# A change to a kernel

A Trainium2 kernel in raw Bass. Each change is traced through the code before it is run; then its result is given, and at the end why.

## The inputs

From the reference program:

~~~python
kernel_name = 'mk_cond_seq_d4_seqx_r2_b2d2cf'
~~~

The reference program's inputs, by name, type and shape:

~~~text
x: float32 [16, 512, 512]
condB_dt: float32 [16]
itok_B_34_63: int32 [16]
fside_Bx16xSxS_0: float32 [16, 16, 512, 512]
itok_B_0_15: int32 [16]
condB_theta: float32 [16]
condB_phi: float32 [16]
mask_Bx1xSxS_bk0: bool [16, 1, 512, 512]
L0_cond_A_grid: float32 [2, 512, 512]
L0_cond_B_grid: float32 [3, 512, 512]
L1_cond_W_ada: float32 [512, 1024]
L1_cond_b_ada: float32 [1024]
L1_cond_Wq: float32 [512, 512]
L1_cond_bq: float32 [512]
L1_cond_Wk: float32 [512, 512]
L1_cond_bk: float32 [512]
L1_cond_Wv: float32 [512, 512]
L1_cond_bv: float32 [512]
L1_cond_Wo: float32 [512, 512]
L1_cond_bo: float32 [512]
L1_cond_W1: float32 [512, 2048]
L1_cond_b1: float32 [2048]
L1_cond_W2: float32 [2048, 512]
L1_cond_b2: float32 [512]
L1_cond_g2: float32 [512]
L1_cond_beta2: float32 [512]
L2_cond_down_W: float32 [128, 512]
L2_cond_down_b: float32 [128]
L2_cond_up_W: float32 [512, 128]
L2_cond_up_b: float32 [512]
L2_cond_expert_W: float32 [16, 128, 128]
L2_cond_expert_b: float32 [16, 128]
L2_cond_domain_emb: float32 [16, 128]
L2_cond_ln_gamma: float32 [512]
L2_cond_ln_beta: float32 [512]
~~~

## The kernel

This version passes the check below. Parts that the changes do not touch are left out, as marked.

~~~python
from contextlib import ExitStack
import numpy as np
import concourse.bass as bass
from concourse import mybir
F32 = mybir.dt.float32
F32R = mybir.dt.float32r
BF16 = mybir.dt.bfloat16
U8 = mybir.dt.uint8
I32 = mybir.dt.int32
ALU = mybir.AluOpType
ACT = mybir.ActivationFunctionType
P = 128
B, S, D = 16, 512, 512
NH, DH = 16, 32
FF = 2048
A, E = 128, 16
TB = S // P
KB = D // P
G = NH * DH // P
HG = P // DH
NF = FF // P
EPS = 1e-5
QSCALE = float(DH) ** -0.5
MASKED = -3.0e38
MIN_START = 1.0e30
MAGIC = 12582912.0
# ... lines 27 to 38 stand in the diff
        self.eng, self.sem, self.base, self.n = eng, sem, base, 0
    def mark(self, ins):
        ins.then_inc(self.sem, 1)
        self.n += 1
    def sync(self):
        self.eng.wait_ge(self.sem, self.base + self.n)
    def __call__(self, ins):
        self.mark(ins)
        self.sync()
# ... lines 48 to 72 left out
def field_step(nc, x, A_grid, B_grid, dt, x1):
    R = S // P
    with ExitStack() as ctx:
        sb = lambda name, shape, t=F32: ctx.enter_context(nc.sbuf_tensor(name, shape, t))
        sem = lambda name: ctx.enter_context(nc.semaphore(name))
# ... lines 78 to 92 left out
        dve_step = sem("dve_step")
# ... lines 94 to 96 left out
        STEPS = 24
# ... lines 98 to 172 left out
def field_edges(nc, x, A_grid, B_grid, dt, x1):
    NE = 4
    with ExitStack() as ctx:
        sb = lambda name, shape, t=F32: ctx.enter_context(nc.sbuf_tensor(name, shape, t))
        sem = lambda name: ctx.enter_context(nc.semaphore(name))
# ... lines 178 to 183 left out
        with nc.Block() as block:
            @block.sync
            def _(sp):
                count = 0
# ... lines 188 to 239 left out
def prepare(nc, keep, step_id, domain, theta, phi, W_ada, b_ada, down_W, up_W, expert_W, expert_b, emb,
            freqs, lane, ada_rows, sel_rows, sel_turned):
    ident = keep["ident"]
    with ExitStack() as ctx:
        sb = lambda name, shape, t=F32: ctx.enter_context(nc.sbuf_tensor(name, shape, t))
        sem = lambda name: ctx.enter_context(nc.semaphore(name))
        bank = [ctx.enter_context(nc.psum_tensor(f"prep_bank{i}", [P, 512], F32)) for i in range(4)]
# ... lines 247 to 261 left out
        turn = sb("turn", [P, 2, B])
# ... lines 263 to 400 left out
def layers(nc, keep, x1, mask, bias, ada_rows, sel_turned, Wq, bq, Wk, bk, Wv, bv, Wo, bo, W1, b1, W2, b2, g2, beta2,
           down_b, up_b, gamma, beta, out):
    ident, scal, down, up_T = keep["ident"], keep["scal"], (keep["down_hi"], keep["down_lo"]), keep["up_T"]
    with ExitStack() as ctx:
        sb = lambda name, shape, t=F32: ctx.enter_context(nc.sbuf_tensor(name, shape, t))
        sem = lambda name: ctx.enter_context(nc.semaphore(name))
        bank = [ctx.enter_context(nc.psum_tensor(f"bank{i}", [P, 512], F32)) for i in range(8)]
        proj, score, turned, context, turns = bank[0:2], bank[2:4], bank[4:6], bank[6], bank[6:8]
        ff_sum = bank[2:6]
        col = {n: sb(f"{n}_col", [P, w]) for n, w in (("bq", G), ("bk", G), ("bv", G), ("b1", NF), ("g2", KB), ("beta2", KB), ("down_b", 1))}
        row = {n: sb(f"{n}_row", [P, D]) for n in ("bo", "b2", "up_b", "gamma", "beta")}
        minus_half = sb("minus_half", [P, TB])
        scale_row, shift_row = sb("scale_row", [P, D]), sb("shift_row", [P, D])
# ... lines 414 to 420 stand in the diff
        stats, agg, fence = sb("stats", [P, TB, 6]), sb("agg", [P, TB, 2]), sb("fence", [P, 8])
        var, rstd = sb("var", [P, TB]), sb("rstd", [P, TB])
        V = sb("V", [P, TB, D])
        Vg = sb("Vg", [P, HG, TB, DH])
        wide = sb("wide", [P, 2, 512])
        parts = sb("parts", [P, 4, 512], F32R)
        stack = sb("stack", [P, HG, 2, 512], F32R)
        prob = [sb(f"prob{j}", [P, TB, S]) for j in range(HG)]
        low, total, inv = (sb(n, [P, 16]) for n in ("low", "total", "inv"))
        probT = sb("probT", [P, TB, S])
        ctxT = sb("ctxT", [P, G, S])
        gel = sb("gel", [P, 2, 512])
# ... lines 433 to 436 left out
        consts_in, half_set = sem("consts_in"), sem("half_set")
        x_in, ada_in, mask_in, sel_in = sem("x_in"), sem("ada_in"), sem("mask_in"), sem("sel_in")
        raw_in = [sem(f"raw_in{s}") for s in range(4)]
        bias_in = [[sem(f"bias_in{j}_{h}") for h in range(2)] for j in range(HG)]
        stack_in = [sem(f"stack_in{j}") for j in range(HG)]
# ... lines 442 to 449 stand in the diff
        v_copied, vg_copied = sem("v_copied"), sem("vg_copied")
        qk_hi, qk_lo = sem("qk_hi"), sem("qk_lo")
        bias_masked, score_full, scored, exped, inverted, normed = (sem(n) for n in ("bias_masked", "score_full", "scored", "exped", "inverted", "normed"))
        probT_full, probT_copied, pv_done, ctx_copied = (sem(n) for n in ("probT_full", "probT_copied", "pv_done", "ctx_copied"))
        ctx_hi, ctx_lo = sem("ctx_hi"), sem("ctx_lo")
        z2_ready, res_biased, geled, g_hi, g_lo, ff2_done = (sem(n) for n in ("z2_ready", "res_biased", "geled", "g_hi", "g_lo", "ff2_done"))
        y_ready, y_biased, hid_wide, hid_ready, mixed, out_ready = (sem(n) for n in ("y_ready", "y_biased", "hid_wide", "hid_ready", "mixed", "out_ready"))
        rows_of = lambda t, b: t[bass.ds(b, 1)].rearrange("o (t p) c -> p (o t) c", p=P)
        bcast = lambda t: t[:].unsqueeze(1).to_broadcast([P, TB, D])
        weight = lambda s, h: w[s][:, h, :].rearrange("p (k n) -> p k n", k=8)
        def chunk_item(b, i, c):
            i, c = (i + 1, c - 4) if c >= 4 else (i, c)
            s = (c + 2) % 4
            return s, ITEMS[s] * b + F_ITEM[s] + i
# ... lines 464 to 470 stand in the diff
                for signal in stack_in:
                    sp.sem_inc(signal, 64)
                for n, src, wd in (("bq", bq, G), ("bk", bk, G), ("bv", bv, G), ("b1", b1, NF), ("g2", g2, KB), ("beta2", beta2, KB), ("down_b", down_b, 1)):
                    sp.dma_start(col[n][:], src.rearrange("(k p) -> p k", p=P), allow_slow_non_contiguous=True).then_inc(consts_in, 16)
                for n, src in (("bo", bo), ("b2", b2), ("up_b", up_b), ("gamma", gamma), ("beta", beta)):
                    sp.dma_start(row[n][:], src.partition_broadcast(P)).then_inc(consts_in, 16)
                def load_weight(s, count, first, second):
                    sp.wait_ge(w_hi[s], count + START)
                    sp.wait_ge(w_lo[s], count + START)
                    for dst, src in (first, second):
# ... lines 481 to 489 stand in the diff
                    src = bias[bass.ds(b, 1), bass.ds(HG * g + j, 1)].rearrange("o h (t p) k -> p (o h t) k", p=P)
                    for h in range(2):
                        sp.dma_start(prob[j][:, 2 * h:2 * h + 2, :], src[:, 2 * h:2 * h + 2, :]).then_inc(bias_in[j][h], 16)
                def load_stack(b, g, j):
                    for quad, (q, step) in enumerate(((0, 2), (1, 1), (0, 3), (1, 2))):
                        sp.dma_start(stack[DH * quad:DH * (quad + 1), j, :, :].bitcast(F32),
                                     parts[DH * j:DH * (j + 1), q:q + step + 1:step, :].bitcast(F32)).then_inc(stack_in[j], 16)
                def group(b, g):
                    n = 4 * b + g
                    sp.wait_ge(probT_full, 16 * n + 4 + START)
                    load_bias(b, g + 1, 0)
                    sp.wait_ge(qk_hi, 2 * n + 4)
                    sp.wait_ge(qk_lo, 2 * n + 4)
                    for j in range(HG):
                        if j == 3:
                            sp.wait_ge(probT_full, 16 * n + 8 + START)
                            load_bias(b, g + 1, 1)
                        if j:
                            sp.wait_ge(score_full, 16 * n + 4 * j + 4)
                        load_stack(b, g + 1, j)
                    for j in (2, 3):
                        sp.wait_ge(probT_full, 16 * n + 4 * j + 4 + START)
                        load_bias(b, g + 1, j)
# ... lines 513 to 555 stand in the diff
                pool.wait_ge(half_set, 1)
                pool.wait_ge(consts_in, 16 * 12)
                def split_lo(s, count):
                    pool.wait_ge(w_hi[s], count + 1 + START)
                    pool.tensor_tensor(w[s][:, 1, :], w_raw[s], w[s][:, 0, :].bitcast(F32), ALU.subtract).then_inc(w_lo[s], 1)
# ... lines 561 to 594 stand in the diff
                    split_lo(*chunk_item(b, 0, 2))
# ... lines 596 to 607 stand in the diff
                    act.wait_ge(raw_in[s], 32 * (count + 1))
                    act.activation(w[s][:, 0, :], w_raw[s], ACT.Copy).then_inc(w_hi[s], 1)
                def turn_hi_from(b, n, src, k):
                    act.activation(xT[0][:, k, :], src, ACT.Copy).then_inc(turn_hi, 1)
# ... lines 612 to 616 left out
                def group(b, g, first, last):
                    n = 4 * b + g
                    for i in range(16):
                        m = 16 * n + i
                        act.wait_ge(probT_full, m + 1 + START)
                        act.wait_ge(pv_done, (64 * b if first and i < 4 else m - 3) + START)
                        act.activation(probT[:, i % 4, :], turned[i % 2][:], ACT.Copy).then_inc(probT_copied, 1)
# ... lines 624 to 657 stand in the diff
                        exp(b, 64 * b + m, m)
                    group(b, 0, True, False)
                    with act.Fori(1, G - 1) as g:
                        group(b, g, False, False)
                    group(b, G - 1, False, True)
                    for g in range(G):
                        if g == 0:
                            act.wait_ge(ctx_copied, NH * b + NH + START)
                        act.activation(xT[0][:, g, :], ctxT[:, g, :], ACT.Copy).then_inc(ctx_hi, 1)
                    act.wait_ge(score_full, 64 * (b + 1))
                    for c in range(2):
                        split_hi(*chunk_item(b, 0, c))
                    act.wait_ge(proj_full[1], FILLS * b + FILL_O + 2 + START)
# ... lines 671 to 674 left out
                    def chunk(i, c, last):
                        f, s = 4 * i + c, c % 2
                        act.wait_ge(proj_read[s], FILLS * b + FILL_F + 2 * i + c // 2 + 1 + START)
                        act.wait_ge(g_lo, NF * b + f - 1 + START)
                        act.activation(gel[:, s, :], wide[:, s, :], ACT.Gelu_apprx_sigmoid).then_inc(geled, 1)
                        act.wait_ge(geled, NF * b + f + 1)
                        act.wait_ge(ff2_done, NF * b + f - 1 + START)
                        act.activation(parts[:, 2 * s, :], gel[:, s, :], ACT.Copy).then_inc(g_hi, 1)
                        if not (last and c):
                            act.wait_ge(ff2_done, NF * b + f + START)
                            split_hi(*chunk_item(b, i, c + 3))
                    with act.Fori(0, NF // 4 - 1) as i:
                        for c in range(4):
# ... lines 688 to 698 stand in the diff
            @block.tensor
            def _(t):
                def split_product(dst, stat, mov, ks, start, stop):
                    n, count = 0, 3 * len(ks)
                    for k in ks:
                        for hs, hm in ((0, 0), (0, 1), (1, 0)):
                            mm = t.matmul(dst, stat(hs, k), mov(hm, k), start=start and n == 0, stop=stop and n == count - 1)
# ... lines 706 to 729 stand in the diff
                    if qb == 0:
                        t.wait_ge(stack_in[j], 64 * (4 * b + g + 1) + 64)
                    t.matmul(score[mm % 2][:], stack[:, j, 0, qb * P:(qb + 1) * P], stack[:, j, 1, :], start=True, stop=True) \
                        .then_inc(score_full, 1)
                def pv(b, m, mm, vals):
# ... lines 735 to 739 left out
                    t.matmul(context[DH * j:DH * (j + 1), :], Vg[:, j, kb, :], probT[:, kb, :], start=kb == 0, stop=kb == TB - 1,
                             tile_position=(0, DH * j)).then_inc(pv_done, 1)
                def group(b, g, first, last):
                    n = 4 * b + g
                    for i in range(16):
# ... lines 745 to 749 left out
                        for q in range(TB):
                            mm = t.transpose(turned[i % 2][:, q * P:(q + 1) * P], prob[j][:, q, kb * P:(kb + 1) * P], ident[:])
                        mm.then_inc(probT_full, 1)
# ... lines 753 to 772 stand in the diff
                    with t.Fori(1, G - 1) as g:
                        group(b, g, False, False)
                    group(b, G - 1, False, True)
                    for mm in (14, 15):
                        pv(b, 64 * b + 48 + mm, mm, None)
                    t.wait_ge(ctx_hi, G * b + G)
# ... lines 779 to 785 stand in the diff
                    t.wait_ge(turn_lo, TURNS * b + 2 * KB + START)
                    def ff1(i, c):
                        s, count = chunk_item(b, i, c)
                        t.wait_ge(w_lo[s], count + 1 + START)
                        t.wait_ge(proj_read[c % 2], FILLS * b + FILL_F + 2 * i + c // 2 + START)
                        split_product(proj[c % 2][:], lambda h, k: weight(s, h)[:, k, :], lambda h, k: xT[h][:, k, :], range(KB), True, True) \
                            .then_inc(proj_full[c % 2], 1)
                    def ff2(i, c, start, stop):
                        s, _ = chunk_item(b, i, c)
                        t.wait_ge(g_lo, NF * b + 4 * i + c + 1 + START)
                        for q in range(TB):
                            mm = split_product(ff_sum[q][:], lambda h, _: parts[:, 2 * (c % 2) + h, q * P:(q + 1) * P],
                                               lambda h, _: w[s][:, h, 512:1024], range(1), start, stop)
                        mm.then_inc(ff2_done, 1)
# ... lines 800 to 803 left out
                    with t.Fori(1, NF // 4) as i:
# ... lines 805 to 809 left out
                    ff2(NF // 4 - 1, 3, False, True)
                    t.wait_ge(y_ready, b + 1)
                    for k in range(KB):
                        turn(b, 2 * KB + k, tok, k)
# ... lines 814 to 852 stand in the diff
                    else:
                        ins = v.tensor_scalar(wide[:, 0, :], proj[0][:], bias_col, QSCALE, ALU.add, ALU.mult)
                    ins.then_inc(proj_read[c], 1)
                def qk_lo_part(b, g, c):
                    v.wait_ge(qk_hi, 8 * b + 2 * g + c + 1)
                    v.tensor_tensor(parts[:, 2 * c + 1, :], wide[:, c, :], parts[:, 2 * c, :].bitcast(F32), ALU.subtract).then_inc(qk_lo, 1)
# ... lines 859 to 865 left out
                def await_scores(n, i):
                    v.wait_ge(score_full, 16 * n + i + 1)
                    if i % 2 == 0:
                        v.wait_ge(bias_masked, 8 * n + i // 2 + 1 + START)
# ... lines 870 to 881 left out
                def group(b, g, first, last):
                    n = 4 * b + g
                    for i in range(16):
# ... lines 885 to 894 left out
                            take_context(b, g if i > 2 else g - 1, (i - 6) // 4 % 4)
                        if i == 3:
                            copy_v(b, g, 3, 16 * n)
# ... lines 898 to 925 stand in the diff
                        copy_v(b, 0, j, 64 * b)
                    for i in range(6):
                        await_scores(4 * b, i)
# ... lines 929 to 935 left out
                    with v.Fori(1, G - 1) as g:
                        group(b, g, False, False)
                    group(b, G - 1, False, True)
                    take_context(b, G - 1, 3)
                    for g in range(G):
# ... lines 941 to 969 stand in the diff
                        ins = v.tensor_tensor(tok[:, q, :], ff_sum[q][:], res[:, q, :], ALU.add)
                    ins.then_inc(y_ready, 1)
                    for k in range(KB):
                        turn_lo_part(b, 2 * KB + k, k, turns[k % 2][:])
                    v.wait_ge(proj_full[0], FILLS * b + FILL_L2 + 1 + START)
# ... lines 975 to 992 stand in the diff
                    sines = tok[:].rearrange("p t (q c) -> p (t q) c", c=4)
                    for h in range(2):
                        link.mark(v.tensor_scalar(sines[:, :, 2 * h:2 * h + 2], quads[:, :, 2 * h:2 * h + 2], cur[:, 4 + 2 * h:5 + 2 * h], None, ALU.mult))
                    link.sync()
                    for h in range(2):
                        for c in range(2):
                            a, o = 2 * h + c, 2 * h + 1 - c
                            ins = v.scalar_tensor_tensor(quads[:, :, a], quads[:, :, a], cur[:, 3 + 2 * h:4 + 2 * h], sines[:, :, o],
                                                         ALU.mult, ALU.add if c == 0 else ALU.subtract)
                            if a < 3:
                                link.mark(ins)
                    ins.then_inc(out_ready, 1)
                    link.sync()
                    assert link.n == STEPS, link.n
def program(nc, x, dt, step_id, bias, domain, theta, phi, mask, A_grid, B_grid, W_ada, b_ada, Wq, bq, Wk, bk, Wv, bv,
            Wo, bo, W1, b1, W2, b2, g2, beta2, down_W, down_b, up_W, up_b, expert_W, expert_b, emb, gamma, beta,
            freqs, lane, identity, out):
    x1 = nc.dram_tensor("x1", [B, S, D], F32).ap()
    ada_rows = nc.dram_tensor("ada_rows", [B, 2 * D], F32).ap()
# ... lines 1012 to 1016 left out
        sb = lambda name, shape, t=F32: ctx.enter_context(nc.sbuf_tensor(name, shape, t))
# ... lines 1018 to 1059 left out
~~~

## The check

Each version is built for the chip and then run in the instruction-level simulator with its race detector on. The run must end, and the outputs must be finite and agree with the reference within bounds. A version can fail by a data race, a semaphore race, a deadlock, NaN or inf, wrong values, a read of memory that it has not written, or a refusal by the build. The simulator fills memory that was never written with NaN and refuses most reads of bytes that still belong to an earlier tile. The race detector takes semaphore waits and drains, with what follows from them, as order. Queue order serves between TensorE's matmuls and transposes, except in the row-tile case below; on another engine it does not order a compute instruction's write after an earlier compute instruction's read, whatever the distance. It also counts as data races, when nothing orders them, two engines on one PSUM bank and 32-partition quadrant, reads included; two matmuls from different row tiles of one tiling mode into one bank and quadrant; and two Pool instructions in which different Q7 cores both read or both write the same 16 partitions, the cores being counted from each operand's start partition. A wait on an engine's compute instruction covers its earlier compute instructions. Most reads of SBUF or PSUM bytes last written under another tensor's name are refused, padding included.

## Change 1, to the kernel above

~~~diff
--- before.py
+++ after.py
@@ -27,12 +27,13 @@
 PI = float(np.pi)
 TWO_PI = (6.28125, 0.0019340515136718750, 1.2556659146713e-06)
 FILLS = 19
-FILL_V, FILL_QK, FILL_O, FILL_F, FILL_L2, FILL_UP = 0, 2, 6, 8, 16, 17
-ITEMS = (10, 6, 4, 4)
-W0_V, W0_QK, W0_O = 0, 1, 5
+FILL_QK0, FILL_V, FILL_QK, FILL_O, FILL_F, FILL_L2, FILL_UP = 0, 1, 2, 6, 8, 16, 17
+ITEMS = (9, 6, 5, 4)
+W0_V, W0_QK, W0_O = 0, 0, 4
 W1_V, W1_O = 0, 1
-F_ITEM = (6, 2, 0, 0)
-START = 2
+W2_QK0 = 0
+F_ITEM = (5, 2, 1, 0)
+START = 4
 TURNS = 12
 class Link:
     def __init__(self, eng, sem, base=0):
@@ -414,7 +415,7 @@
         mask8, mask_add = sb("mask8", [P, TB, S], U8), sb("mask_add", [P, TB, S], BF16)
         sel_T = sb("sel_T", [A, A])
         cur = sb("cur", [P, 8])
-        tok_in = sb("tok_in", [P, TB, D])
+        xin = sb("xin", [P, TB, D])
         tok = sb("tok", [P, TB, D])
         res = sb("res", [P, TB, D])
         xT = [sb(f"xT{h}", [P, KB, S], F32R) for h in range(2)]
@@ -442,8 +443,8 @@
         out_done = sem("out_done")
         dve_step = sem("dve_step")
         var_ready, rstd_ready = sem("var_ready"), sem("rstd_ready")
-        x_used, tok_ready, mask_ready = sem("x_used"), sem("tok_ready"), sem("mask_ready")
-        tok_biased = sem("tok_biased")
+        tok_ready, mask_ready = sem("tok_ready"), sem("mask_ready")
+        xin_biased = sem("xin_biased")
         w_hi, w_lo = [sem(f"w_hi{s}") for s in range(4)], [sem(f"w_lo{s}") for s in range(4)]
         turn_full, turn_hi, turn_lo, turn_wide = sem("turn_full"), sem("turn_hi"), sem("turn_lo"), sem("turn_wide")
         proj_full, proj_read = [sem(f"proj_full{s}") for s in range(2)], [sem(f"proj_read{s}") for s in range(2)]
@@ -464,7 +465,7 @@
         with nc.Block() as block:
             @block.sync
             def _(sp):
-                for signal in (*w_hi, *w_lo, *proj_full, *proj_read, probT_full, x_used, tok_ready, mask_ready, mixed, ff2_done,
+                for signal in (*w_hi, *w_lo, *proj_full, *proj_read, probT_full, tok_ready, mask_ready, mixed, ff2_done,
                                vg_copied, pv_done, g_lo, turn_lo, scored, probT_copied, ctx_copied, bias_masked, out_ready):
                     sp.sem_inc(signal, START)
                 sp.sem_inc(out_done, 16)
@@ -481,9 +482,9 @@
                         sp.dma_start(dst, src).then_inc(raw_in[s], 16)
                 raw = lambda s, h: w_raw[s][:, 512 * h:512 * h + 512]
                 blocks = lambda s, h: raw(s, h).rearrange("p (k n) -> p k n", k=4)
-                def load_qk(b, g):
-                    load_weight(0, ITEMS[0] * b + W0_QK + g, *(
-                        (blocks(0, h), t[:, bass.ds(P * g, P)].rearrange("(k p) n -> p k n", p=P)) for h, t in ((0, Wq), (1, Wk))))
+                def load_qk(s, count, g):
+                    load_weight(s, count, *(
+                        (blocks(s, h), t[:, bass.ds(P * g, P)].rearrange("(k p) n -> p k n", p=P)) for h, t in ((0, Wq), (1, Wk))))
                 def load_rows(s, count, t, k):
                     load_weight(s, count, *((raw(s, h), t[P * (k + h):P * (k + h + 1), :]) for h in range(2)))
                 def load_bias(b, g, j):
@@ -513,43 +514,50 @@
                 def load_chunk(s, count, f):
                     load_weight(s, count, (blocks(s, 0), W1[:, bass.ds(P * f, P)].rearrange("(k p) n -> p k n", p=P)),
                                 (raw(s, 1), W2[bass.ds(P * f, P), :]))
-                with sp.Fori(0, B) as b:
-                    sp.wait_ge(probT_full, 64 * b + START)
-                    for j in range(2):
-                        load_bias(b, 0, j)
-                    sp.wait_ge(x_used, b + START)
-                    sp.dma_start(tok_in[:], rows_of(x1, b)).then_inc(x_in, 16)
-                    sp.wait_ge(tok_ready, b + START)
-                    sp.dma_start(scale_row[:], ada_rows[bass.ds(b, 1), 0:D].rearrange("o c -> (o c)").partition_broadcast(P)).then_inc(ada_in, 16)
-                    sp.dma_start(shift_row[:], ada_rows[bass.ds(b, 1), D:2 * D].rearrange("o c -> (o c)").partition_broadcast(P)).then_inc(ada_in, 16)
+                def load_input(b, batch):
+                    sp.dma_start(xin[:], rows_of(x1, batch)).then_inc(x_in, 16)
+                    for part, dst in enumerate((scale_row, shift_row)):
+                        sp.dma_start(dst[:], ada_rows[bass.ds(batch, 1), part * D:(part + 1) * D].rearrange("o c -> (o c)").partition_broadcast(P)) \
+                            .then_inc(ada_in, 16)
                     sp.wait_ge(mask_ready, b + START)
-                    sp.dma_start(mask8[:], mask[bass.ds(b, 1), 0].rearrange("o (t p) k -> p (o t) k", p=P)).then_inc(mask_in, 16)
+                    sp.dma_start(mask8[:], mask[bass.ds(batch, 1), 0].rearrange("o (t p) k -> p (o t) k", p=P)).then_inc(mask_in, 16)
+                def load_first_weights(b):
+                    load_qk(2, ITEMS[2] * b + W2_QK0, 0)
                     load_rows(0, ITEMS[0] * b + W0_V, Wv, 0)
                     load_rows(1, ITEMS[1] * b + W1_V, Wv, 2)
-                    for j in range(2, HG):
-                        load_bias(b, 0, j)
-                    load_qk(b, 0)
+                load_input(0, 0)
+                load_first_weights(0)
+                for j in range(HG):
+                    load_bias(0, 0, j)
+                with sp.Fori(0, B) as b:
+                    following = (b + 1) % B
                     sp.wait_ge(mixed, b + START)
                     sp.dma_start(sel_T[:], sel_turned[bass.ds(b, 1)].rearrange("o a c -> a (o c)")).then_inc(sel_in, 16)
-                    load_qk(b, 1)
+                    load_qk(0, ITEMS[0] * b + W0_QK + 1, 1)
                     load_rows(1, ITEMS[1] * b + W1_O, Wo, 2)
-                    sp.wait_ge(ff2_done, NF * b + START)
                     sp.wait_ge(qk_hi, 8 * b + 2)
                     sp.wait_ge(qk_lo, 8 * b + 2)
                     for j in range(HG):
                         load_stack(b, 0, j)
-                    load_qk(b, 2)
+                    load_qk(0, ITEMS[0] * b + W0_QK + 2, 2)
                     group(b, 0)
-                    load_qk(b, 3)
+                    load_qk(0, ITEMS[0] * b + W0_QK + 3, 3)
                     group(b, 1)
                     load_rows(0, ITEMS[0] * b + W0_O, Wo, 0)
                     group(b, 2)
                     sp.wait_ge(vg_copied, NH * (b + 1) + START)
                     for c in range(4):
                         load_chunk(*chunk_item(b, 0, c), c)
-                    with sp.Fori(1, NF // 4) as i:
+                    for s in range(2):
+                        sp.wait_ge(proj_read[s], FILLS * b + FILL_O + 2 + START)
+                    load_input(b + 1, following)
+                    for i in range(1, NF // 4):
                         for c in range(4):
                             load_chunk(*chunk_item(b, i, c), 4 * i + c)
+                        sp.wait_ge(probT_full, 64 * (b + 1) + START)
+                        for j in ((0,), (1, 2), (3,))[i - 1]:
+                            load_bias(following, 0, j)
+                    load_first_weights(b + 1)
             @block.gpsimd
             def _(pool):
                 pool.memset(minus_half[:], -0.5).then_inc(half_set, 1)
@@ -561,34 +569,30 @@
                 def root(count):
                     pool.wait_ge(var_ready, count)
                     pool.tensor_tensor(rstd[:], var[:], minus_half[:], ALU.pow).then_inc(rstd_ready, 1)
-                def add_mask(b, g, j):
-                    for h in range(2):
+                def add_mask(b, g, j, halves=(0, 1)):
+                    for h in halves:
                         pool.wait_ge(bias_in[j][h], 16 * (4 * b + g + 1))
                         half = prob[j][:, 2 * h:2 * h + 2, :]
                         pool.tensor_tensor(half, half, mask_add[:, 2 * h:2 * h + 2, :], ALU.add).then_inc(bias_masked, 1)
                 def group(b, g):
-                    for j in (2, 3):
-                        add_mask(b, g, j)
                     add_mask(b, g + 1, 0)
                     split_lo(0, ITEMS[0] * b + W0_QK + g + 2)
-                    add_mask(b, g + 1, 1)
+                    for j in (1, 2, 3):
+                        add_mask(b, g + 1, j)
+                root(1)
+                split_lo(2, W2_QK0)
+                split_lo(0, W0_V)
+                split_lo(1, W1_V)
+                pool.wait_ge(mask_ready, 1 + START)
+                for j in range(HG):
+                    add_mask(0, 0, j)
                 with pool.Fori(0, B) as b:
-                    split_lo(0, ITEMS[0] * b + W0_V)
-                    root(3 * b + 1)
-                    split_lo(1, ITEMS[1] * b + W1_V)
-                    pool.wait_ge(mask_ready, b + 1 + START)
-                    add_mask(b, 0, 0)
-                    split_lo(0, ITEMS[0] * b + W0_QK)
-                    add_mask(b, 0, 1)
                     pool.wait_ge(turn_full, TURNS * b + KB)
-                    pool.tensor_tensor(tok[:], tok[:], bcast(row["bo"]), ALU.add).then_inc(tok_biased, 1)
+                    pool.tensor_tensor(xin[:], xin[:], bcast(row["bo"]), ALU.add).then_inc(xin_biased, 1)
                     split_lo(0, ITEMS[0] * b + W0_QK + 1)
+                    split_lo(1, ITEMS[1] * b + W1_O)
                     for g in range(G - 1):
                         group(b, g)
-                        if g == 0:
-                            split_lo(1, ITEMS[1] * b + W1_O)
-                    for j in (2, 3):
-                        add_mask(b, G - 1, j)
                     for c in range(2):
                         split_lo(*chunk_item(b, 0, c))
                     root(3 * b + 2)
@@ -596,12 +600,20 @@
                     pool.wait_ge(z2_ready, b + 1)
                     pool.tensor_tensor(res[:], res[:], bcast(row["b2"]), ALU.add).then_inc(res_biased, 1)
                     split_lo(*chunk_item(b, 0, 3))
-                    with pool.Fori(1, NF // 4) as i:
-                        for c in range(4):
-                            split_lo(*chunk_item(b, i, c))
+                    for c in range(4):
+                        split_lo(*chunk_item(b, 1, c))
+                    pool.wait_ge(mask_ready, b + 2 + START)
+                    for f in range(8, NF):
+                        split_lo(*chunk_item(b, f // 4, f % 4))
+                        add_mask(b + 1, 0, (f - 8) // 2, (f % 2,))
+                        if f == 10:
+                            root(3 * b + 3)
+                    split_lo(2, ITEMS[2] * (b + 1) + W2_QK0)
+                    split_lo(0, ITEMS[0] * (b + 1) + W0_V)
                     pool.wait_ge(y_ready, b + 1)
                     pool.tensor_tensor(res[:], tok[:], bcast(row["up_b"]), ALU.add).then_inc(y_biased, 1)
-                    root(3 * b + 3)
+                    split_lo(1, ITEMS[1] * (b + 1) + W1_V)
+                    root(3 * b + 4)
             @block.scalar
             def _(act):
                 def split_hi(s, count):
@@ -624,34 +636,40 @@
                         if not (last and i + 5 >= 16):
                             exp(b, m + 5, i + 5)
                         if i in (2, 3) and not last:
-                            q_hi(b, g + 1, i - 2)
+                            q_hi(b, g + 1, i - 2, FILL_QK + g + 1)
                         if i == 8 and not last:
                             act.wait_ge(proj_full[1], FILLS * b + FILL_QK + g + 2 + START)
                             split_hi(0, ITEMS[0] * b + W0_QK + g + 2)
-                def q_hi(b, g, c):
+                def q_hi(b, g, c, fill):
                     if c == 0:
                         for j in range(HG):
                             act.wait_ge(stack_in[j], 64 * (4 * b + g) + 64)
-                    act.wait_ge(proj_read[c], FILLS * b + FILL_QK + g + 1 + START)
+                    act.wait_ge(proj_read[c], FILLS * b + fill + 1 + START)
                     act.activation(parts[:, 2 * c, :], wide[:, c, :], ACT.Copy).then_inc(qk_hi, 1)
-                with act.Fori(0, B) as b:
+                def split_first(b):
+                    split_hi(2, ITEMS[2] * b + W2_QK0)
+                    act.wait_ge(ff2_done, NF * b - 1 + START)
+                    split_hi(0, ITEMS[0] * b + W0_V)
+                def split_last(b):
                     act.wait_ge(ff2_done, NF * b + START)
-                    split_hi(0, ITEMS[0] * b + W0_V)
                     split_hi(1, ITEMS[1] * b + W1_V)
+                def input_parts(b):
                     for k in range(KB):
                         act.wait_ge(turn_full, TURNS * b + k + 1)
                         if k == 0:
-                            act.wait_ge(proj_full[0], FILLS * b + START)
+                            act.wait_ge(proj_full[0], FILLS * b - (FILLS - FILL_L2 - 1) + START)
                         turn_hi_from(b, k, turns[k % 2][:], k)
+                    for c in range(2):
+                        q_hi(b, 0, c, FILL_QK0)
                     act.wait_ge(vg_copied, NH * b + START)
                     for t in range(TB):
                         act.wait_ge(proj_full[t % 2], FILLS * b + FILL_V + t // 2 + 1 + START)
                         act.activation(V[:, t, :], proj[t % 2][:], ACT.Copy).then_inc(proj_read[t % 2], 1)
-                    act.wait_ge(proj_full[1], FILLS * b + FILL_QK + START)
-                    split_hi(0, ITEMS[0] * b + W0_QK)
-                    for c in range(2):
-                        q_hi(b, 0, c)
-                    act.wait_ge(proj_full[1], FILLS * b + FILL_QK + 1 + START)
+                split_first(0)
+                split_last(0)
+                input_parts(0)
+                with act.Fori(0, B) as b:
+                    act.wait_ge(proj_full[1], FILLS * b + FILL_V + 2 + START)
                     split_hi(0, ITEMS[0] * b + W0_QK + 1)
                     split_hi(1, ITEMS[1] * b + W1_O)
                     for m in range(5):
@@ -688,11 +706,15 @@
                             chunk(i, c, False)
                     for c in range(4):
                         chunk(NF // 4 - 1, c, True)
+                        if c == 3:
+                            split_first(b + 1)
                     for k in range(KB):
                         act.wait_ge(turn_full, TURNS * b + 2 * KB + k + 1)
                         turn_hi_from(b, 2 * KB + k, turns[k % 2][:], k)
+                    split_last(b + 1)
                     act.wait_ge(hid_wide, b + 1)
                     act.activation(gel[:, 0, :], wide[:, 0, :], ACT.Gelu).then_inc(hid_ready, 1)
+                    input_parts(b + 1)
                     act.wait_ge(out_ready, b + 1 + START)
                     act.dma_start(rows_of(out, b), res[:]).then_inc(out_done, 16)
                 act.wait_ge(out_done, 16 * B + 16)
@@ -706,24 +728,34 @@
                             n += 1
                     return mm
                 def turn(b, n, src, k):
-                    t.wait_ge(turn_lo, (TURNS * b + n - 1 if n else TURNS * b) + START)
+                    t.wait_ge(turn_lo, TURNS * b + n - 1 + START)
                     for q in range(TB):
                         mm = t.transpose(turns[k % 2][:, q * P:(q + 1) * P], src[:, q, k * P:(k + 1) * P], ident[:])
                     mm.then_inc(turn_full, 1)
                 def v_weight(h, k):
                     return w[k // 2][:, h, 512 * (k % 2):512 * (k % 2) + 512]
-                def rows_product(b, fill, x_sem, weights_ready):
+                def rows_product(b, fill):
                     for q in range(TB):
                         t.wait_ge(proj_read[q % 2], FILLS * b + fill + q // 2 + START)
                         split_product(proj[q % 2][:], lambda h, k: xT[h][:, k, q * P:(q + 1) * P], v_weight, range(KB), True, True) \
                             .then_inc(proj_full[q % 2], 1)
-                def qk(b, g, c):
-                    t.wait_ge(proj_read[c], FILLS * b + FILL_QK + g + START)
+                def qk(b, c, fill, s, count):
+                    t.wait_ge(proj_read[c], FILLS * b + fill + START)
                     if c == 0:
-                        t.wait_ge(w_hi[0], ITEMS[0] * b + W0_QK + g + 1 + START)
-                        t.wait_ge(w_lo[0], ITEMS[0] * b + W0_QK + g + 1 + START)
-                    split_product(proj[c][:], lambda h, k: weight(0, h)[:, KB * c + k, :], lambda h, k: xT[h][:, k, :], range(KB), True, True) \
+                        t.wait_ge(w_lo[s], count + 1 + START)
+                    split_product(proj[c][:], lambda h, k: weight(s, h)[:, KB * c + k, :], lambda h, k: xT[h][:, k, :], range(KB), True, True) \
                         .then_inc(proj_full[c], 1)
+                def input_turn(b, k):
+                    if k == 0:
+                        t.wait_ge(tok_ready, b + 1 + START)
+                    turn(b, k, xin, k)
+                def input_products(b):
+                    t.wait_ge(turn_lo, TURNS * b + KB + START)
+                    for c in range(2):
+                        qk(b, c, FILL_QK0, 2, ITEMS[2] * b + W2_QK0)
+                    t.wait_ge(w_lo[0], ITEMS[0] * b + W0_V + 1 + START)
+                    t.wait_ge(w_lo[1], ITEMS[1] * b + W1_V + 1 + START)
+                    rows_product(b, FILL_V)
                 def score_block(b, m, mm, g):
                     j, qb = (mm % 16) // 4, mm % 4
                     t.wait_ge(scored, (m - 1 if not isinstance(g, int) or g or mm >= 2 else 64 * b) + START)
@@ -753,20 +785,14 @@
                         if not (last and i + 6 >= 16):
                             score_block(b, m + 6, i + 6, g + (i + 6) // 16 if not first or i + 6 >= 16 else 0)
                         if not last and i in (0, 1):
-                            qk(b, g + 1, i)
+                            qk(b, i, FILL_QK + g + 1, 0, ITEMS[0] * b + W0_QK + g + 1)
                         if not (first and i < 2):
                             head = 4 * n + (i - 2) // 4
                             pv(b, m - 2, (i - 2) % 16, (head + 1, NH * b if first else head - 3))
+                for k in range(KB):
+                    input_turn(0, k)
+                input_products(0)
                 with t.Fori(0, B) as b:
-                    t.wait_ge(tok_ready, b + 1 + START)
-                    for k in range(KB):
-                        turn(b, k, tok, k)
-                    t.wait_ge(w_lo[0], ITEMS[0] * b + W0_V + 1 + START)
-                    t.wait_ge(w_lo[1], ITEMS[1] * b + W1_V + 1 + START)
-                    t.wait_ge(turn_lo, TURNS * b + KB + START)
-                    rows_product(b, FILL_V, None, None)
-                    qk(b, 0, 0)
-                    qk(b, 0, 1)
                     for m in range(6):
                         score_block(b, 64 * b + m, m, 0)
                     group(b, 0, True, False)
@@ -779,7 +805,7 @@
                     t.wait_ge(ctx_lo, G * b + G)
                     t.wait_ge(w_lo[0], ITEMS[0] * b + W0_O + 1 + START)
                     t.wait_ge(w_lo[1], ITEMS[1] * b + W1_O + 1 + START)
-                    rows_product(b, FILL_O, None, None)
+                    rows_product(b, FILL_O)
                     t.wait_ge(z2_ready, b + 1)
                     for k in range(KB):
                         turn(b, KB + k, tok, k)
@@ -814,39 +840,55 @@
                     t.wait_ge(turn_lo, TURNS * b + 3 * KB + START)
                     split_product(proj[0][:], lambda h, k: down[h][:, k, :], lambda h, k: xT[h][:, k, :], range(KB), True, True) \
                         .then_inc(proj_full[0], 1)
+                    for k in range(2):
+                        input_turn(b + 1, k)
                     t.wait_ge(hid_ready, b + 1)
                     t.wait_ge(sel_in, 16 * (b + 1))
                     t.matmul(proj[1][:], sel_T[:], gel[:, 0, :], start=True, stop=True).then_inc(proj_full[1], 1)
+                    for k in range(2, KB):
+                        input_turn(b + 1, k)
                     t.wait_ge(mixed, b + 1 + START)
                     for q in range(TB):
                         t.wait_ge(proj_read[q % 2], FILLS * b + FILL_UP + q // 2 + START)
                         t.matmul(proj[q % 2][:], wide[:, 1, q * P:(q + 1) * P], up_T[:], start=True, stop=True).then_inc(proj_full[q % 2], 1)
+                    input_products(b + 1)
             @block.vector
             def _(v):
-                STEPS = 46
+                STEPS, FIRST_STEPS = 53, 20
                 v.wait_ge(consts_in, 16 * 12)
-                def normalise(link, b, n, src, dst, done):
+                def variances(link, src):
                     for q in range(TB):
                         link.mark(v.bn_stats(stats[:, q, :], src[:, q, :]))
+                    aggregate(link)
+                def aggregate(link):
                     link.sync()
                     link.mark(v.tensor_copy(fence[:, 7:8], stats[:, TB - 1, 0:1]))
                     for q in range(TB):
                         link.mark(v.bn_aggr(agg[:, q, :], stats[:, q, :]))
                     link.sync()
                     v.tensor_scalar(var[:], agg[:, :, 1], EPS, None, ALU.add).then_inc(var_ready, 1)
-                    v.wait_ge(rstd_ready, 3 * b + n)
-                    for q in range(TB):
-                        ins = v.tensor_scalar(dst[:, q, :], src[:, q, :], agg[:, q, 0:1], rstd[:, q:q + 1], ALU.subtract, ALU.mult)
-                        if q == TB - 1 and done is not None:
-                            ins.then_inc(done, 1)
-                        else:
-                            link.mark(ins)
-                    link.sync()
+                def normalise(dst, src, q):
+                    return v.tensor_scalar(dst[:, q, :], src[:, q, :], agg[:, q, 0:1], rstd[:, q:q + 1], ALU.subtract, ALU.mult)
+                def number_mask(b):
+                    v.wait_ge(mask_in, 16 * (b + 1))
+                    v.wait_ge(bias_masked, 32 * b + START)
+                    v.tensor_scalar(mask_add[:], mask8[:], MASKED, None, ALU.mult).then_inc(mask_ready, 1)
+                def adapt(link, b, q, root):
+                    if q == 0:
+                        v.wait_ge(rstd_ready, root)
+                        v.wait_ge(ada_in, 32 * (b + 1))
+                    link(normalise(xin, xin, q))
+                    link(v.tensor_tensor(xin[:, q, :], xin[:, q, :], scale_row[:], ALU.mult))
+                    ins = v.tensor_tensor(xin[:, q, :], xin[:, q, :], shift_row[:], ALU.add)
+                    if q == TB - 1:
+                        ins.then_inc(tok_ready, 1)
+                    else:
+                        link.mark(ins)
                 def turn_lo_part(b, n, k, src):
                     v.wait_ge(turn_hi, TURNS * b + n + 1)
                     v.tensor_tensor(xT[1][:, k, :], src, xT[0][:, k, :].bitcast(F32), ALU.subtract).then_inc(turn_lo, 1)
-                def qk_wide(b, g, c):
-                    v.wait_ge(proj_full[c], FILLS * b + FILL_QK + g + 1 + START)
+                def qk_wide(b, g, c, fill):
+                    v.wait_ge(proj_full[c], FILLS * b + fill + 1 + START)
                     bias_col = col["bk" if c else "bq"][:, bass.ds(g, 1)]
                     if c:
                         ins = v.tensor_scalar(wide[:, 1, :], proj[1][:], bias_col, None, ALU.add)
@@ -898,28 +940,28 @@
                         elif i % 4 == 3 and not last:
                             copy_v(b, g + 1, i // 4 - 1, 16 * n + i - 3)
                         if not last and i in (2, 3):
-                            qk_wide(b, g + 1, i - 2)
+                            qk_wide(b, g + 1, i - 2, FILL_QK + g + 1)
                         if not last and i in (4, 5):
                             qk_lo_part(b, g + 1, i - 4)
+                def first_qk(b):
+                    for c in range(2):
+                        qk_wide(b, 0, c, FILL_QK0)
+                    for c in range(2):
+                        qk_lo_part(b, 0, c)
+                link = Link(v, dve_step)
+                number_mask(0)
+                v.wait_ge(x_in, 16)
+                variances(link, xin)
+                for q in range(TB):
+                    adapt(link, 0, q, 1)
+                for k in range(KB):
+                    turn_lo_part(0, k, k, turns[k % 2][:])
+                first_qk(0)
+                assert link.n == FIRST_STEPS, link.n
                 with v.Fori(0, B) as b:
-                    link = Link(v, dve_step, STEPS * b)
-                    v.wait_ge(mask_in, 16 * (b + 1))
-                    v.wait_ge(bias_masked, 32 * b + START)
-                    v.tensor_scalar(mask_add[:], mask8[:], MASKED, None, ALU.mult).then_inc(mask_ready, 1)
+                    link = Link(v, dve_step, STEPS * b + FIRST_STEPS)
                     v.wait_ge(out_ready, b + START)
                     link(v.tensor_copy(cur[:], scal[:, bass.ds(b, 1), :].rearrange("p o c -> p (o c)")))
-                    v.wait_ge(x_in, 16 * (b + 1))
-                    normalise(link, b, 1, tok_in, tok_in, None)
-                    v.wait_ge(ada_in, 32 * (b + 1))
-                    v.tensor_tensor(tok[:], tok_in[:], bcast(scale_row), ALU.mult).then_inc(x_used, 1)
-                    v.wait_ge(x_used, b + 1 + START)
-                    v.tensor_tensor(tok[:], tok[:], bcast(shift_row), ALU.add).then_inc(tok_ready, 1)
-                    for k in range(KB):
-                        turn_lo_part(b, k, k, turns[k % 2][:])
-                    for c in range(2):
-                        qk_wide(b, 0, c)
-                    for c in range(2):
-                        qk_lo_part(b, 0, c)
                     v.wait_ge(proj_read[0], FILLS * b + FILL_V + 2 + START)
                     v.wait_ge(proj_read[1], FILLS * b + FILL_V + 2 + START)
                     for j in range(3):
@@ -941,29 +983,44 @@
                         v.wait_ge(ctx_hi, G * b + g + 1)
                         v.tensor_tensor(xT[1][:, g, :], ctxT[:, g, :], xT[0][:, g, :].bitcast(F32), ALU.subtract).then_inc(ctx_lo, 1)
                     v.wait_ge(out_done, 16 * b + 16)
-                    v.wait_ge(tok_biased, b + 1)
+                    v.wait_ge(xin_biased, b + 1)
                     for q in range(TB):
                         v.wait_ge(proj_full[q % 2], FILLS * b + FILL_O + q // 2 + 1 + START)
-                        v.tensor_tensor(res[:, q, :], proj[q % 2][:], tok[:, q, :], ALU.add).then_inc(proj_read[q % 2], 1)
+                        v.tensor_tensor(res[:, q, :], proj[q % 2][:], xin[:, q, :], ALU.add).then_inc(proj_read[q % 2], 1)
                     for s in range(2):
                         v.wait_ge(proj_read[s], FILLS * b + FILL_O + 2 + START)
-                    normalise(link, b, 2, res, tok, z2_ready)
+                    variances(link, res)
+                    v.wait_ge(rstd_ready, 3 * b + 2)
+                    for q in range(TB):
+                        ins = normalise(tok, res, q)
+                        if q < TB - 1:
+                            link.mark(ins)
+                    ins.then_inc(z2_ready, 1)
                     for k in range(KB):
                         v.wait_ge(turn_full, TURNS * b + KB + k + 1)
                         v.tensor_scalar(wide[:, k % 2, :], turns[k % 2][:], col["g2"][:, k:k + 1], col["beta2"][:, k:k + 1], ALU.mult, ALU.add) \
                             .then_inc(turn_wide, 1)
                         v.wait_ge(turn_wide, KB * b + k + 1)
                         turn_lo_part(b, KB + k, k, wide[:, k % 2, :])
-                    def widen(i, s):
-                        v.wait_ge(proj_full[s], FILLS * b + FILL_F + i + 1 + START)
-                        v.tensor_scalar(wide[:, s, :], proj[s][:], col["b1"][:, bass.ds(2 * i + s, 1)], None, ALU.add).then_inc(proj_read[s], 1)
-                    def gelu_lo(i, s):
-                        v.wait_ge(g_hi, NF * b + 2 * i + s + 1)
-                        v.tensor_tensor(parts[:, 2 * s + 1, :], gel[:, s, :], parts[:, 2 * s, :].bitcast(F32), ALU.subtract).then_inc(g_lo, 1)
-                    with v.Fori(0, NF // 2) as i:
-                        for s in range(2):
-                            widen(i, s)
-                            gelu_lo(i, s)
+                    def widen(f):
+                        v.wait_ge(proj_full[f % 2], FILLS * b + FILL_F + f // 2 + 1 + START)
+                        v.tensor_scalar(wide[:, f % 2, :], proj[f % 2][:], col["b1"][:, f:f + 1], None, ALU.add).then_inc(proj_read[f % 2], 1)
+                    def gelu_lo(f):
+                        v.wait_ge(g_hi, NF * b + f + 1)
+                        v.tensor_tensor(parts[:, 2 * (f % 2) + 1, :], gel[:, f % 2, :], parts[:, 2 * (f % 2), :].bitcast(F32), ALU.subtract).then_inc(g_lo, 1)
+                    for f in range(NF):
+                        widen(f)
+                        gelu_lo(f)
+                        if f == 3:
+                            number_mask(b + 1)
+                        if f == 4:
+                            v.wait_ge(x_in, 16 * (b + 2))
+                        if 4 <= f < 8:
+                            link.mark(v.bn_stats(stats[:, f - 4, :], xin[:, f - 4, :]))
+                        if f == 7:
+                            aggregate(link)
+                        if f >= 8 and f % 2:
+                            adapt(link, b + 1, (f - 8) // 2, 3 * b + 3)
                     v.wait_ge(ff2_done, NF * b + NF + START)
                     v.wait_ge(res_biased, b + 1)
                     for q in range(TB):
@@ -975,18 +1032,27 @@
                     v.tensor_scalar(wide[:, 0, :], proj[0][:], col["down_b"][:, 0:1], None, ALU.add).then_inc(proj_read[0], 1)
                     v.wait_ge(proj_read[0], FILLS * b + FILL_L2 + 1 + START)
                     v.sem_inc(hid_wide, 1)
+                    for k in range(2):
+                        turn_lo_part(b + 1, k, k, turns[k % 2][:])
                     v.wait_ge(hid_ready, b + 1)
                     v.wait_ge(proj_full[1], FILLS * b + FILL_L2 + 1 + START)
                     v.tensor_scalar(wide[:, 1, :], proj[1][:], cur[:, 0:1], cur[:, 2:3], ALU.mult, ALU.add).then_inc(proj_read[1], 1)
                     v.wait_ge(proj_read[1], FILLS * b + FILL_L2 + 1 + START)
                     v.scalar_tensor_tensor(wide[:, 1, :], gel[:, 0, :], cur[:, 1:2], wide[:, 1, :], ALU.mult, ALU.add).then_inc(mixed, 1)
+                    for k in range(2, KB):
+                        turn_lo_part(b + 1, k, k, turns[k % 2][:])
                     v.wait_ge(y_biased, b + 1)
                     for q in range(TB):
                         v.wait_ge(proj_full[q % 2], FILLS * b + FILL_UP + q // 2 + 1 + START)
                         v.tensor_tensor(res[:, q, :], proj[q % 2][:], res[:, q, :], ALU.add).then_inc(proj_read[q % 2], 1)
                     for s in range(2):
                         v.wait_ge(proj_read[s], FILLS * b + FILL_UP + 2 + START)
-                    normalise(link, b, 3, res, res, None)
+                    variances(link, res)
+                    first_qk(b + 1)
+                    v.wait_ge(rstd_ready, 3 * b + 4)
+                    for q in range(TB):
+                        link.mark(normalise(res, res, q))
+                    link.sync()
                     link(v.tensor_tensor(res[:], res[:], bcast(row["gamma"]), ALU.mult))
                     link(v.tensor_tensor(res[:], res[:], bcast(row["beta"]), ALU.add))
                     quads = res[:].rearrange("p t (q c) -> p (t q) c", c=4)
~~~

### Trace

1. Hunks in order. Constants: FILL_QK0=0, V=1, QK groups 1-3 at 3-5, ITEMS=(9,6,5,4), START=4. `tok_in` becomes `xin`; `x_used` goes, `tok_biased` becomes `xin_biased`. SP: `load_input`, `load_first_weights`, a prologue, next-batch loads inside batch b, static chunk loop. Pool: masks of (b+1,0) and first splits moved forward, roots renumbered. ACT: `split_first`, `split_last`, `input_parts`. PE: `input_turn`, `input_products`. DVE: `variances`/`adapt`/`first_qk`, static FFN loop, STEPS=53.

2. Are fills numbered consistently? Per bank: QK0 0, V 1-2, groups 3,4,5 through `FILL_QK + g + 1`, O 6-7, F 8-15, L2 16, UP 17-18, so 19. For g=0, PE waits `proj_read` 19b+3+START and DVE waits `proj_full` 19b+4+START. These agree. ACT's split for g+2 waits 19b+4+START, the end of group 1's K product.

3. Weight slots. Slot 0: V 0, QK 1-3, O 4, F 5-8, nine. Slot 1: V, O, F 2-5, six. Slot 2: QK0, F 1-4, five. Slot 3: four. Does `split_hi` overwrite a read weight? In the last chunk, f=15, ACT has `ff2_done` 16b+14+START, so f=12 in slot 2 is read. `split_first(b+1)` then waits 16b+15, freeing f=14 in slot 0, and `split_last` waits 16b+16, freeing slot 1. QK0's slot 2 is reused for f=0 long after the V products. W0_QK+1 and W1_O wait for V's second bank-1 fill, the last reader. Each free is covered.

4. Link count. Prologue: 4+1+4=9, adapt 2+1 for three rows plus 2, 11; total 20. Loop: cur 1, variances 9, tok 3, bn_stats 4 plus aggregate 5, adapt 11, variances 9, res 4, gamma and beta 2, sines 2, quads 3: 53. Both constants hold. The old sum was 1+13+12+13+7=46, so the unshown lines hold no link step.

5. DVE WAR. Does `aggregate` at f=7 overwrite `agg[:,3]` while `normalise(tok,res,3)` reads it? That instruction signals `z2_ready` only, but PE waits it and DVE later waits `turn_full` 12b+5, so it is ordered. `stats` rows are freed by the sync after bn_aggr. `adapt` syncs normalise and multiply; the add follows a sync. xin's bn_stats are synced before xin is overwritten. `tok` is free because the top of the batch waits `out_ready`.

6. xin. Who touches it? DMA, DVE bn_stats and adapt, PE transposes, pool bo add after `turn_full` 12b+4, DVE add after `xin_biased` b+1. The next DMA waits both `proj_read` at 19b+8+START, after those adds. scale/shift reads are earlier DVE instructions and are covered. mask8 reload waits `mask_ready` b+1+START. `x_in` 16(b+2), `ada_in` 32(b+2) and `mask_in` 16(b+2) are exact totals, no later load being in flight.

7. mask_add. `number_mask(b+1)` at f=3 waits `bias_masked` 32(b+1)+START. Pool's order (n,j,h) gives 8 per group, 32 per batch, so all readers are done. Pool then waits `mask_ready` b+2+START. prob reload waits `probT_full` 64(b+1)+START, the last transpose of the batch.

8. rstd and var. Counts: prologue 1, res 3b+2, xin 3b+3, final 3b+4. Each pool write of rstd waits a `var_ready` issued after the earlier rstd readers; each var write follows a rstd wait. Ordered.

9. Turns, banks 6 and 7. `input_turn(b+1,0)` waits `turn_lo` 12b+11+START: indices 0..10 read, and turns[0]'s last was index 10. k=1 waits all twelve. k=2 needs lo 0, given by DVE before `hid_ready`; k=3 needs lo 1. For n=0 the wait is 3, START being 4. Context in bank 6: `input_products` waits `turn_lo` for all four, and pv follows on PE. Bank conflicts do not arise here.

10. xT. ACT's k=0 waits `proj_full[0]` 19(b+1)-2+START = 19b+17+START, the down product, its last reader. xT[1] follows `turn_hi`. For b=0 the value is 2, met.

11. wide, parts, stack. `first_qk` writes wide[:,0] after `hid_ready`, and wide[:,1] after all UP fills are waited. parts[:,0] is written in `q_hi(b+1,0,0)` after `stack_in` 64*4(b+1)+64, which equals 64 initial plus 4b+4 loads, and after `ff2_done`. SP dropped `ff2_done`, but its `qk_hi` wait follows ACT's `ff2_done` 16(b+1)+START wait in `split_last` and its `proj_read` wait for the QK0 fill, so stack is free. V: `vg_copied` NH*(b+1)+START.

12. Could the FFN phase deadlock? DVE at f=9 waits root 3b+3, issued by pool after split f=10 and add_mask for head 1, half 0. split f=10 needs ACT's chunk 7, which needs ff2(6). Head 1's bias is loaded after chunk 11's load, which needs chunk 7's split. All precede DVE f=9. Pool's wait for the mask needs DVE f=3, which needs SP `load_input`, after chunks 0-3. Head 3's bias follows loads 12-15, needing splits 8-11, before pool f=14. No cycle.

13. Attention phase: pool does head (g+1,0), the split, then heads 1-3. DVE first needs head 1 of g+1 at i=14; the split needs ACT i=8, whose raw weights SP loaded before group g. Head 3 comes after `probT_full` 16n+16, which also needs head 0's bias and the stacks of group g+1, and SP loads these before that wait. Progress holds.

14. Tail of batch: ACT does turn_hi, gelu, `input_parts(b+1)`, then `out_ready`. `input_parts` needs PE QK0 and V; V's fill waits DVE `first_qk`, which precedes the rstd 3b+4 wait. Pool's root(3b+4) waits ACT's `split_last`, already done. DVE then sets `out_ready`. No circular wait.

15. Last trip: following = 0, so loads stay in bounds; every prefetch is consumed by waits at index B. `bass.ds(following, 1)` takes a modulo of a loop value; the Trainium skill does not say whether it builds, and the printed lines give no reason to refuse. New operands are SBUF for pool, and PSUM reads are by ACT and DVE only. SBUF size is unchanged.

16. Weighing: no race, cycle or stale read found. The riskiest new access is ACT's early overwrite of xT[0] for batch b+1, closed by `act.wait_ge(proj_full[0], FILLS * b - (FILLS - FILL_L2 - 1) + START)`. Remaining doubt lies in unshown lines and the modulo. The forecast is a pass.

Verdict before the run: it passes the check (chance of passing: 84 in 100).

### Result

The version passed the check.

## Why change 1 passed

A near version failed with a data race:

~~~text
RaceCondition: Single-core race (core 0)
WRITE(w0) without proper synchronization with prior op READ(w0) which is PE instruction #1050, but this WRITE is only synchronized with PE instructions through #1038.
Prior Instruction I-3983 :  PE Matmult out=[dt.float32@bank5_set:[[512, 128], [1, 512]]] in=[dt.float32r@w0_set+512:[[2048, 128], [1, 512]], dt.float32r@parts_set+896:[[2048, 128], [1, 128]]] start_tensor_calc=False stop_tensor_calc=False tile_size=(128, 128) tile_position=(0, 0)  update:S[ff2_done]++1
[cut]
~~~

From that version to this one:

~~~diff
--- before.py
+++ after.py
@@ -649,4 +649,5 @@
                 def split_first(b):
                     split_hi(2, ITEMS[2] * b + W2_QK0)
+                    act.wait_ge(ff2_done, NF * b - 1 + START)
                     split_hi(0, ITEMS[0] * b + W0_V)
                 def split_last(b):
~~~

The break was closest at w0. `chunk_item` gives `s = (c + 2) % 4`, so f=14 (c=2) sits in slot 0 and f=15 in slot 1. `split_first(b + 1)`, called straight after ACT's chunk 15, rewrites `w[0]` with the next batch's V weights. By then chunk 15 has waited only for 16b+14+START, which covers ff2 of f=0 to 13. The line `act.wait_ge(ff2_done, NF * b - 1 + START)`, called with b+1, asks for 16b+15+START and so covers ff2 of f=14.

The near version lacks that line, and its message fits exactly. The prior read is of `w0_set+512` with `parts_set+896`, that is `parts[:, 1, 384:512]`, into bank5, which is `ff_sum[3]`, and it increments `ff2_done`. This is the last matmul of an ff2 on slot 0. One ff2 has 4 × 3 = 12 matmuls, and 1050 − 1038 = 12, so the writer was synchronised exactly one ff2 short. The message does not print the writer; ACT's split is the likely one.

The deciding rule comes from the message and the stated check: a write on another engine needs a wait that covers the earlier PE read. Slot 1 is kept by `split_last`, which waits for 16b+16+START. Slot 2's last chunk, f=12, is already covered by 16b+14.

On a chip. No chip run of this version is shown, and a pass in the simulator leaves that open.

The trace in hindsight. The forecast was right. Step 3 decided it: it names f=14 in slot 0 and the wait for 16b+15, the very line whose absence raced. The recounts agree: 20 and 53 link steps, 19 fills, 32 masks per batch, and 12b+11 for the first input turn. Step 13's "at i=14" rests on left-out lines of DVE's `group`. Step 9's "Bank conflicts do not arise here" is asserted more than shown. Step 16 ranks the xT[0] overwrite as riskiest; that access is closed as said, though the near run broke at w0. The pass settles step 15's doubt about the modulo in `following`, which builds, and the doubt about the unshown lines as far as the simulator's check goes.

To carry over. When the next batch's weight split is moved ahead into the current batch's tail, work out for each slot which chunk reads it last, and check that the completion count waited for includes that chunk's product rather than the one before.
